# A change to a kernel

A Trainium2 kernel in raw Bass. Each change is traced through the code before it is run; then its result is given, and at the end why.

## The inputs

From the reference program:

~~~python
kernel_name = 'mk_xattn_ffn_d1_seqx_r4_3e3110'
~~~

The reference program's inputs, by name, type and shape:

~~~text
x: float32 [1, 2048, 256]
ctx_1024: float32 [1, 1601, 256]
L0_xattn_Wq: float32 [256, 256]
L0_xattn_bq: float32 [256]
L0_xattn_Wk: float32 [256, 256]
L0_xattn_bk: float32 [256]
L0_xattn_Wv: float32 [256, 256]
L0_xattn_bv: float32 [256]
L0_xattn_Wo: float32 [256, 256]
L0_xattn_bo: float32 [256]
L0_ffn_W_in: float32 [256, 1024]
L0_ffn_b_in: float32 [1024]
L0_ffn_W_out: float32 [1024, 256]
L0_ffn_b_out: float32 [256]
~~~

## The kernel

This version passes the check below. Parts that the changes do not touch are left out, as marked.

~~~python
import concourse.bass as bass
from concourse import mybir
from contextlib import ExitStack
import numpy as np
T = 2048
TC = 1601
D = 256
FF = 1024
NA, NB = 128, 16
NS, NG, NJ = 64, 16, 4
NM = 32
TOPK = int(2 * np.log(T))
AF = TC // NB
AP = 112
def shape_tables():
    a, b = np.arange(NA), np.arange(NB)
    F = np.zeros((NA, NS, 2))
    for s in range(NS):
        F[:, s, 0] = np.cos(2 * np.pi * ((s * a) % NA) / NA)
        F[:, s, 1] = -np.sin(2 * np.pi * ((s * a) % NA) / NA)
    F[:, 0, 1] = 1.0 - 2.0 * (a % 2)
    U = np.zeros((NS, NM, NB, 2))
    V = np.zeros((NS, NM, NB, 2))
# ... lines 24 to 44 left out
    P = V * (sign / D)[:, :, None, None]
    rows = [AF + 1 if x < TC - AF * NB else AF for x in range(NB)]
    ind = np.stack([F[0:rows[x]].sum(0) for x in range(NB)], 1)
    EK = np.zeros((2, NA, NS, 2))
# ... lines 49 to 53 left out
    def by_row(x):
        return x.reshape(NG, NJ, NM, 32).transpose(1, 2, 0, 3).reshape(128, -1)
    out = {
        "F": F.reshape(NA, 128),
        "IN1": np.tile(ind[:, 1].reshape(1, 128), (128, 1)),
        "IN0": np.tile(ind[:, 0].reshape(1, 128), (128, 1)),
        "IND": ind.reshape(NG, 128).T,
        "BO": np.concatenate([np.tile([float(NA), 0.0], NB), np.zeros(96)])[:, None],
# ... lines 62 to 65 left out
        "G": np.concatenate([np.tile(np.eye(NG), (NJ, 1)), np.zeros((64, NG))], 0),
# ... lines 67 to 82 left out
def build(nc, x, ctx_in, wqT, wkT, wvT, wo, winT, wout, cols, rows, tabf, tabi, tabr, turn, out, at):
    f32, bf16, f16 = mybir.dt.float32, mybir.dt.bfloat16, mybir.dt.float16
    ALU, ACT, AX = mybir.AluOpType, mybir.ActivationFunctionType, mybir.AxisListType
    MAGIC = 12582912.0
    YS = 2048.0
    TAKEN = -3.3e38
    NCONST = 384 + tabr.shape[1]
    es = ExitStack()
    with es:
        SL = 4096
        arena = es.enter_context(nc.sbuf_tensor("arena", [128, 9 * SL], f32))
        def slot(n, cols=SL, skip=0):
            return arena[:, n * SL + skip:n * SL + skip + cols]
        xs = slot(0)
        cx = slot(1)
        xh = slot(2)
        xt = slot(3)
        BU = slot(4, 2048).rearrange("p (g c) -> p g c", g=NG)
        MIX = slot(4, 2048, 2048).rearrange("p (g c) -> p g c", g=NG)
        ct = slot(5)
        yn = slot(6)
        qt = slot(7)
        wraw = slot(8)
        H = arena[:, 1 * SL:5 * SL].rearrange("p (f t) -> p f t", f=8)
# ... lines 107 to 111 left out
        def sb(name, shape, dt=f32):
            return es.enter_context(nc.sbuf_tensor(name, shape, dt))
        tabs = sb("tabs", [128, NCONST])
        def tb(name, p=128):
            return tabs[0:p, at[name][0]:at[name][1]]
        def tb3(name):
            return tb(name).rearrange("p (g c) -> p g c", g=NG)
        wqT_s = slot(6, 514).rearrange("p (h n) -> p h n", h=2)
        wkT_s, wvT_s, wo_s = (slot(6, 512, 514 + 512 * i).rearrange("p (h n) -> p h n", h=2) for i in range(3))
# ... lines 121 to 143 left out
        def small(n, p=128):
            sq[0] += n
            return sm[0:p, sq[0] - n:sq[0]]
        eps, one, posM, negM, mhalf, ve = *(small(1) for _ in range(5)), small(4)
        ucol, bqbk, bsum, cshift = small(2), small(2), small(1), small(1)
        st = small(96).rearrange("p (b k) -> p b k", b=NB)
        mv = small(32).rearrange("p (b k) -> p b k", b=NB)
        sd, rs, nt, nmr = small(16), small(16), small(16), small(16)
        warm = small(2)
        ab, m32, ex, above, eq, tied, pre = small(16), small(32), small(32), small(32), small(32), small(32), small(32)
        mean, thr = m32[:, 16:32], small(2)
        negmx, zr, rz, eqrow, neq = (small(1) for _ in range(5))
        m16 = small(16, NB)
        v16, exv, eqv = small(16), small(16), small(16)
        cand = scr[0:NB, 2, 0:256]
        left = scr[0:NB, 2, 256:256 + 128]
        left2 = scr[:, 2, 512:512 + 256]
        r1, r2 = small(16), small(16)
        wx, wm, wom = small(8), small(8), small(8)
        gf, rf, bnd, wg, rwg = small(8), small(8), small(8), small(1), small(1)
        ss1, ss2 = small(8), small(8)
        ym, hm, am, yb, hb = small(5), small(20), small(1), small(1), small(1)
        ysc, yrho, hsc, sc1, sc2 = small(1), small(1), small(1), small(8), small(1)
        a1, a2 = small(1, 1), small(1, 1)
        ones = sb("ones", [128, 128])
        inv = sb("inv", [1, 128])
        identb = sb("identb", [128, 128], f16)
        ps = es.enter_context(nc.psum_tensor("ps", [128, 8, 512], f32))
        def sem(name):
            return es.enter_context(nc.semaphore(name))
        names = ("ld_F ld_in ld_turn ld_wqk ld_tab ld_wv ld_win ld_wout ld_col ld_row "
                 "pe dve_link act_link pool_const ind_ready ind0_ready x2b_ready nz_ready "
                 "xh_a xh_d qt_ready wqk_ready qc_ready ucol_ready bb_ready cb_ready ss1_ready ss2_ready wini_ready win_ready woui_ready woutq_ready wvo_ready bvo_ready bvb_ready gram_a gram_d ab_ready own_ready "
                 "mean_ready shift_ready wide_zero cand_ready v16_ready ex_ready eq_ready zr_ready rz_ready pre_ready wn_ready "
                 "vh_ready mix_a mix_d os_a os_d tr_a x2_ready sd_ready "
                 "var_ready rs_ready y_a y_d yt_ready am_ready sc1_ready winq_ready "
                 "wom_ready wg_ready gf_ready rf_ready yu_a yu_d yhi_p yrho_ready yq_ready h_ready hm_ready hsc_ready "
                 "yq_scale hi_p hi_a n_a n_d lo_d of_a o_d o_p o_last out_done ct_ready ones_ready pool_chain iv_a x2_p y_p xt_a identb_ready").split()
        S = {n: sem(n) for n in names}
        ld_ctx = [sem(f"ld_ctx{i}") for i in range(5)]
        ld_xs = [sem(f"ld_x{i}") for i in range(4)]
        order = []
        order += [("HT", 0)] + [("CD", i) for i in range(8)] + [("GG", 0), ("GG", 1), ("SM", 0)]
        order += [("KP", i) for i in range(4)] + [("XD", i) for i in range(4)] + [("KP", 4), ("KP", 5)]
        order += [("XD", i) for i in range(4, 8)] + [("CB", 0), ("WVO", 0), ("BVO", 0), ("KP", 6), ("KP", 7)]
        order += [("VP", i) for i in range(4)]
        order += [("WG1", 0), ("GR", 0), ("WG2", 0), ("GR", 1), ("UU", 0), ("VP", 4), ("UU", 1), ("IN", 0), ("VP", 5), ("IN", 1)]
        order += [("VP", 6), ("ME", 0), ("TM", 0), ("SH", 0), ("VP", 7), ("VP", 8), ("BC", 0)]
        order += [("VP", 9), ("VP", 10), ("EQ", 0), ("VP", 11), ("VP", 12), ("EE", 0), ("WB", 0), ("WB", 1), ("VP", 13), ("VP", 14)]
        order += [("OO", i) for i in range(4)] + [("VP", 15)] + [("OO", i) for i in range(4, 8)] + [("TR", 0), ("TR", 1)]
        for i in range(6):
            order += [("IV", i), ("TR", i + 2)]
        order += [("IV", 6), ("IV", 7), ("HT", 1)] + [("HT", 3)] * (1 - len(order) % 2)
        order += [("TY", i) for i in range(4)] + [("HT", 2)] + [("TY", i) for i in range(4, 8)] + [("AM", 0)]
        order += [("M1", i) for i in range(32)] + [("HM", 0)] + [("M2", i) for i in range(8)]
        nth = {u: n for n, u in enumerate(order)}
        emptied = {
            "HT": lambda i: [],
            "CD": lambda i: [(S["ct_ready"], i + 1)],
            "GG": lambda i: [(S["wqk_ready"], i + 1), (S["qc_ready"], i + 1)],
            "SM": lambda i: [(S["ucol_ready"], 1)],
            "CB": lambda i: [(S["cb_ready"], 1)],
            "XD": lambda i: [(S["xt_a"], i + 1)],
            "KP": lambda i: [(S["qt_ready"], i + 1)],
            "GR": lambda i: [(S["gram_a"], i + 1), (S["gram_d"], i + 1)],
            "WVO": lambda i: [(S["wvo_ready"], 1)],
            "BVO": lambda i: [(S["bvo_ready"], 1)],
            "UU": lambda i: [(S["ab_ready"], i + 1)],
            "VP": lambda i: [(S["vh_ready"], i + 1 + (i > 0))],
            "IN": lambda i: [(S["own_ready"], i + 1)],
            "ME": lambda i: [(S["mean_ready"], 1)],
            "EE": lambda i: [(S["mix_a"], 1), (S["mix_d"], 1)],
            "SH": lambda i: [(S["shift_ready"], 1)],
            "WG1": lambda i: [(S["wg_ready"], 1)],
            "WG2": lambda i: [(S["gf_ready"], 1)],
            "WB": lambda i: [(S["winq_ready"], i + 1)],
            "TM": lambda i: [(S["cand_ready"], 1)],
            "BC": lambda i: [(S["v16_ready"], 1)],
            "EQ": lambda i: [(S["pre_ready"], 1)],
            "OO": lambda i: [(S["os_a" if i % 2 == 0 else "os_d"], i // 2 + 1)],
            "TR": lambda i: [(S["tr_a"], i + 1)],
            "IV": lambda i: [iv_emptied(i)],
            "TY": lambda i: [(S["yt_ready"], i + 1)],
            "AM": lambda i: [(S["yq_scale"], 1)],
            "M1": lambda i: [(S["h_ready"], i // 2 + 1 if i < 2 * PAIRS else i + 1 - PAIRS)],
            "HM": lambda i: [(S["hsc_ready"], 1)],
            "M2": lambda i: [stored(i)],
        }
        POOL_SUMS = (4,)
        def added(i):
            by_pool = sum(k <= i for k in POOL_SUMS)
            return (S["x2_p"], by_pool) if i in POOL_SUMS else (S["x2_ready"], i + 1 - by_pool)
        def iv_emptied(i):
            return (S["iv_a"], sum(k <= i for k in POOL_SUMS)) if i in POOL_SUMS else added(i)
        Y_BLOCKS = {"y_a": (0, 1, 4, 5, 8, 9, 12, 13), "y_p": (2, 3, 6, 7, 10, 11, 14, 15)}
        def y_done(*blocks):
            counts = [(k, sum(b <= max(blocks) for b in own)) for k, own in Y_BLOCKS.items() if set(own) & set(blocks)]
            return [(S[k], n) for k, n in counts]
        PAIRS = 13
        POOL_FINALS = (5,)
        ACT_HIGHS = (4, 7, 10, 13, 14, 15)
        POOL_HIGHS = tuple(n for n in range(16) if n not in ACT_HIGHS)
        STORES = (0, 1, 2, 3, 4, 6, 5)
        def piece(h, n):
            return h[:, n % 8, 1024 * (n // 8):1024 * (n // 8) + 1024]
        def low_piece(n):
            f, c = n % 8, n // 8
            return (Hlo5 if f < 4 else Hlo8)[:, f % 4, 1024 * c:1024 * c + 1024]
        def hidden_done(n):
            return n + 1 if n < PAIRS else 2 * n + 2 - PAIRS
        def high_done(n):
            by_act = sum(k <= n for k in ACT_HIGHS)
            return (S["hi_a"], by_act) if n in ACT_HIGHS else (S["hi_p"], n + 1 - by_act)
        def stored(i):
            by_pool = sum(k <= i for k in POOL_FINALS)
            return (S["o_p"], by_pool) if i in POOL_FINALS else (S["o_d"], i + 1 - by_pool)
        def bank(stage, i):
            return ps[:, nth[stage, i] % 8, :]
        def filled(eng, stage, i):
            eng.wait_ge(S["pe"], nth[stage, i] + 1)
        def take_bank(pe, stage, i):
            n = nth[stage, i]
            if n >= 8:
                prev, k = order[n - 8]
                for s, v in emptied[prev](k):
                    pe.wait_ge(s, v)
            return bank(stage, i)
        block = es.enter_context(nc.Block())
        @block.sync
        def _(sp):
# ... lines 274 to 277 left out
            for i in range(4):
                sp.dma_start(xs[:, 1024 * i:1024 * i + 1024], x[i]).then_inc(ld_xs[i], 16)
                if i == 1:
                    sp.dma_start(tabs[:, 128:384], tabi).then_inc(S["ld_in"], 16)
# ... lines 282 to 288 left out
            for i in STORES:
                sp.wait_ge(*stored(i))
                sp.dma_start(out[i], xs[:, 512 * i:512 * i + 512]).then_inc(S["out_done"], 16)
            sp.wait_ge(S["o_last"], 1)
            sp.dma_start(out[7, :, 0:256], xs[:, 3584:3840]).then_inc(S["out_done"], 16)
            sp.wait_ge(S["out_done"], 9 * 16)
        def reciprocal_root(e, lo, hi, chain, first):
            r, n_, w = rs[:, lo:hi], nt[:, lo:hi], mv[:, lo:hi, 1]
            chain(first)
            chain(e.scalar_tensor_tensor(out=n_, in0=w, scalar=1e-5, in1=r, op0=ALU.add, op1=ALU.mult))
            chain(e.scalar_tensor_tensor(out=n_, in0=n_, scalar=-0.5, in1=r, op0=ALU.mult, op1=ALU.mult))
            chain(e.scalar_tensor_tensor(out=r, in0=n_, scalar=1.5, in1=r, op0=ALU.add, op1=ALU.mult))
            return e.scalar_tensor_tensor(out=nmr[:, lo:hi], in0=mv[:, lo:hi, 0], scalar=-1.0, in1=r,
                                          op0=ALU.mult, op1=ALU.mult)
        @block.gpsimd
        def _(pool):
            g = nc.gpsimd
            chained = [0]
            def chain(ins_):
                chained[0] += 1
                ins_.then_inc(S["pool_chain"], 1)
                pool.wait_ge(S["pool_chain"], chained[0])
            g.memset(ones[:], 1.0).then_inc(S["ones_ready"], 1)
            pool.wait_ge(S["ones_ready"], 1)
            g.memset(one, 1.0)
            g.memset(inv[:], 1.0 / 32767.0)
# ... lines 315 to 321 left out
            g.memset(MIX, 0.0).then_inc(S["nz_ready"], 1)
            pool.wait_ge(S["ld_in"], 16)
            i4 = indr[:].rearrange("p (s b r) -> p s b r", b=NB, r=2)
            g.tensor_copy(i4, tb("IN1").rearrange("p (s r) -> p s r", r=2).unsqueeze(2).to_broadcast([128, NS, NB, 2]))\
             .then_inc(S["ind0_ready"], 1)
            pool.wait_ge(S["ind0_ready"], 1)
            g.tensor_copy(i4[:, :, 0, :], tb("IN0").rearrange("p (s r) -> p s r", r=2)).then_inc(S["ind_ready"], 1)
            pool.wait_ge(S["ld_tab"], 16)
            g.tensor_copy(identb[:], tb("I")).then_inc(S["identb_ready"], 1)
            win3 = wraw[:, 0:2048].rearrange("p (f d) -> p f d", f=8)
            wou3 = wraw[:, 2048:4096].rearrange("p (f d) -> p f d", f=8)
            pool.wait_ge(S["ss1_ready"], 1)
            for f in range(8):
                ins_ = g.tensor_scalar(wint[:, f, :], win3[:, f, :], ss1[:, f:f + 1], 1.0, ALU.mult, ALU.mult)
            ins_.then_inc(S["wini_ready"], 1)
            pool.wait_ge(S["wini_ready"], 1)
            g.tensor_copy(winq_t, wint).then_inc(S["win_ready"], 1)
            pool.wait_ge(S["ss2_ready"], 1)
            pool.wait_ge(S["win_ready"], 1)
            for f in range(8):
                ins_ = g.tensor_scalar(wint[:, f, :], wou3[:, f, :], ss2[:, f:f + 1], 1.0, ALU.mult, ALU.mult)
            ins_.then_inc(S["woui_ready"], 1)
            pool.wait_ge(S["woui_ready"], 1)
            g.tensor_copy(woutq[:], wint).then_inc(S["woutq_ready"], 1)
            x3 = xs.rearrange("p (b d) -> p b d", b=NB)
            y3 = yn.rearrange("p (b d) -> p b d", b=NB)
            for n, i in enumerate(POOL_SUMS):
                pool.wait_ge(S["iv_a"], n + 1)
                g.tensor_tensor(xs[:, 512 * i:512 * i + 512], scr[:, n, 0:512], xs[:, 512 * i:512 * i + 512], ALU.add).then_inc(S["x2_p"], 1)
            def normalise(n):
                pool.wait_ge(S["rs_ready"], n + 3)
                for b in Y_BLOCKS["y_p"]:
                    if b // 8 == n:
                        g.tensor_scalar(y3[:, b, :], x3[:, b, :], rs[:, b:b + 1], nmr[:, b:b + 1], ALU.mult, ALU.add).then_inc(S["y_p"], 1)
            yt3 = qt.rearrange("p (h t) -> p h t", h=2)
            def y_high(c):
                pool.wait_ge(S["yt_ready"], 2 * c + 2)
                g.tensor_scalar(yhi[:, :, 512 * c:512 * c + 512], yt3[:, :, 512 * c:512 * c + 512], YS, 1.0, ALU.mult, ALU.mult)\
                 .then_inc(S["yhi_p"], 1)
            def high(n):
                pool.wait_ge(S["h_ready"], hidden_done(n))
                g.tensor_scalar(piece(Hhi, n), piece(H, n), gf[:, n % 8:n % 8 + 1], 1.0, ALU.mult, ALU.mult).then_inc(S["hi_p"], 1)
            def biased(q):
                qs = slice(4 * q, 4 * q + 4)
                g.tensor_tensor(x3[:, qs, :], x3[:, qs, :], rowv[:, D:2 * D].unsqueeze(1).to_broadcast([128, 4, D]), ALU.add)\
                 .then_inc(S["x2b_ready"], 1)
            normalise(0)
            y_high(0)
            normalise(1)
            y_high(1)
            pool.wait_ge(S["yq_ready"], 3)
            y_high(2)
            y_high(3)
            pool.wait_ge(S["gf_ready"], 1)
            pool.wait_ge(S["ld_row"], 16)
            pool.wait_ge(S["yt_ready"], 8)
            for k, n in enumerate(POOL_HIGHS):
                if 1 <= k <= 4:
                    biased(k - 1)
                if k == 4:
                    pool.wait_ge(S["yu_a"], 4)
                    pool.wait_ge(S["yhi_p"], 4)
                high(n)
            def final(k):
                i = POOL_FINALS[k]
                pool.wait_ge(S["of_a"], k + 1)
                g.tensor_tensor(xs[:, 512 * i:512 * i + 512], fin[:, k, :], xs[:, 512 * i:512 * i + 512], ALU.add).then_inc(S["o_p"], 1)
            pool.wait_ge(S["x2b_ready"], 4)
            for k in range(len(POOL_FINALS)):
                final(k)
        def windows(w):
            return bass.AP(tensor=w.tensor, offset=w.offset + 1, ap=[list(w.ap[0]), [4, 4], [1, 4], [1, NB]])
        def wide_rows(part):
            return wide[:, part, :].rearrange("p (x l b r) -> p r x l b", x=4, l=4, r=2)[:, part]
        def kernel_rows(j, lag):
            return MIX[32 * j:32 * j + 32, :, 32 * j:32 * j + 32].rearrange("p g (x b r) -> p x g b r", x=4, r=2)[:, :, :, 3 - lag, :]
        def spectrum_rows(j, lag):
            o = bank("EE", 0)[32 * lag:32 * lag + 32, :]
            return o.rearrange("p (x g j r) -> p x g j r", x=4, g=NG, j=NJ)[:, :, :, j, :]
        def spectrum(h, q):
            return cx[:, h * 2048:(h + 1) * 2048].rearrange("p (b s r) -> p b s r", b=NB, r=2)[:, :, 16 * q:16 * q + 16]
        def spread(buf, h, bq):
            v = buf[:, h * 2048:(h + 1) * 2048].rearrange("p (s b r) -> p b s r", b=NB, r=2)
            return v[:, 4 * bq:4 * bq + 4]
        @block.scalar
        def _(act):
            a = nc.scalar
            linked = [0]
            def link(ins_):
                linked[0] += 1
                ins_.then_inc(S["act_link"], 1)
                act.wait_ge(S["act_link"], linked[0])
# ... lines 414 to 417 left out
            for i in range(8):
                filled(act, "CD", i)
                a.copy(spread(ct, i % 2, i // 2), bank("CD", i).rearrange("p (b s r) -> p b s r", b=4, r=2)).then_inc(S["ct_ready"], 1)
            x3 = xs.rearrange("p (b d) -> p b d", b=NB)
            xh3 = xh.rearrange("p (b d) -> p b d", b=NB)
            y3 = yn.rearrange("p (b d) -> p b d", b=NB)
            def normalise_x(k):
                act.wait_ge(S["var_ready"], k + 1)
                a.activation(sd[:, 8 * k:8 * k + 8], mv[:, 8 * k:8 * k + 8, 1], ACT.Sqrt, bias=eps).then_inc(S["sd_ready"], 1)
                act.wait_ge(S["rs_ready"], k + 1)
                for b in range(8 * k + 4, 8 * k + 8):
                    ins_ = a.activation(xh3[:, b, :], x3[:, b, :], ACT.Identity, bias=nmr[:, b:b + 1], scale=rs[:, b:b + 1])
                ins_.then_inc(S["xh_a"], 1)
            for h in range(2):
                filled(act, "GG", h)
                a.copy(wqk[:, h, :], bank("GG", h)[:, 0:256]).then_inc(S["wqk_ready"], 1)
            for h in range(2):
                a.mul(vbc[:, h, :], bank("GG", h)[:, 256:257].to_broadcast([128, 128]), 1.0 / D).then_inc(S["qc_ready"], 1)
            normalise_x(0)
            def x_spectrum(*units):
                for i in units:
                    filled(act, "XD", i)
                    a.copy(spread(xt, i % 2, i // 2), bank("XD", i).rearrange("p (b s r) -> p b s r", b=4, r=2)).then_inc(S["xt_a"], 1)
            x_spectrum(0, 1, 2, 3)
            normalise_x(1)
            x_spectrum(4, 5, 6, 7)
            filled(act, "WVO", 0)
            a.copy(wvo[:].rearrange("p h n -> p (h n)"), bank("WVO", 0)).then_inc(S["wvo_ready"], 1)
            filled(act, "BVO", 0)
            a.copy(bvo[:], bank("BVO", 0)[:, 0:D]).then_inc(S["bvo_ready"], 1)
            for i in range(2):
                filled(act, "GR", i)
                for j in (0, 1):
                    q = slice(32 * j, 32 * j + 32)
                    ins_ = a.copy(gram[q, 8 * i:8 * i + 8, :],
                                  bank("GR", i).rearrange("p (g c) -> p g c", g=8)[q, :, q])
                ins_.then_inc(S["gram_a"], 1)
# ... lines 455 to 457 left out
            act.wait_ge(S["shift_ready"], 1)
            a.activation(ex, m32, ACT.Exp, bias=negmx).then_inc(S["ex_ready"], 1)
            a.activation(exv[:, 0:TOPK], v16[:, 0:TOPK], ACT.Exp, bias=negmx, accum_out=zr).then_inc(S["zr_ready"], 1)
            filled(act, "EE", 0)
            act.wait_ge(S["nz_ready"], 1)
            act.wait_ge(S["rz_ready"], 1)
            for lag in (0, 1):
                for j in range(NJ):
                    ins_ = a.mul(kernel_rows(j, lag), spectrum_rows(j, lag), rz[32 * j:32 * j + 32])
            ins_.then_inc(S["mix_a"], 1)
            for i in range(2):
                filled(act, "WB", i)
                a.copy(winq[:, i, :], bank("WB", i).bitcast(f16)).then_inc(S["winq_ready"], 1)
            for i in range(0, 8, 2):
                filled(act, "OO", i)
                a.copy(spectrum(0, i // 2), bank("OO", i).rearrange("p (s b r) -> p b s r", b=NB, r=2)).then_inc(S["os_a"], 1)
            a.activation(warm[:, 0:1], one, ACT.Sqrt)
            def transposed(*units):
                for i in units:
                    filled(act, "TY", i)
                    y = bank("TY", i).rearrange("p (h t) -> p h t", h=2)
                    a.copy(qt.rearrange("p (h t) -> p h t", h=2)[:, :, 256 * i:256 * i + 256], y).then_inc(S["yt_ready"], 1)
            def normalise(n):
                act.wait_ge(S["rs_ready"], n + 3)
                for b in Y_BLOCKS["y_a"]:
                    if b // 8 == n:
                        a.activation(y3[:, b, :], x3[:, b, :], ACT.Identity, bias=nmr[:, b:b + 1], scale=rs[:, b:b + 1]).then_inc(S["y_a"], 1)
            def turned(i):
                filled(act, "TR", i)
                a.copy(ct[:, 512 * i:512 * i + 512], bank("TR", i)).then_inc(S["tr_a"], 1)
            def deviation(n):
                act.wait_ge(S["var_ready"], n + 3)
                a.activation(sd[:, 8 * n:8 * n + 8], mv[:, 8 * n:8 * n + 8, 1], ACT.Sqrt, bias=eps).then_inc(S["sd_ready"], 1)
            def taken(n):
                filled(act, "IV", POOL_SUMS[n])
                a.copy(scr[:, n, 0:512], bank("IV", POOL_SUMS[n])).then_inc(S["iv_a"], 1)
            for i in range(6):
                turned(i)
            taken(0)
            turned(6)
            turned(7)
            deviation(0)
            normalise(0)
            transposed(0, 1)
            deviation(1)
            transposed(2, 3)
            normalise(1)
            transposed(4, 5, 6, 7)
            yt3 = qt.rearrange("p (h t) -> p h t", h=2)
            def y_round(c):
                a.mul(n16[:, c, :].rearrange("p (h t) -> p h t", h=2), yt3[:, :, 512 * c:512 * c + 512], ysc).then_inc(S["yu_a"], 1)
            a.activation(warm[:, 1:2], one, ACT.Gelu)
            act.wait_ge(S["yq_scale"], 1)
            a.mul(n16[:, 0, 512:1024], yt3[:, 1, 0:512], ysc).then_inc(S["yu_a"], 1)
            y_round(1)
            y_round(2)
            act.wait_ge(S["sc1_ready"], 1)
            def gelu(n, k=0, count=2):
                c, f = n // 8, n % 8
                t0 = 1024 * c + 512 * k
                b0 = nth["M1", 2 * n + k] % 8
                filled(act, "M1", 2 * n + k + count - 1)
                a.activation(H[:, f, t0:t0 + 512 * count], ps[:, b0:b0 + count, :].rearrange("p n c -> p (n c)"), ACT.Gelu,
                             bias=colv[:, 6 + f:7 + f], scale=sc1[:, f:f + 1]).then_inc(S["h_ready"], 1)
            def high(n):
                act.wait_ge(S["h_ready"], hidden_done(n))
                a.mul(piece(Hhi, n), piece(H, n), gf[:, n % 8:n % 8 + 1]).then_inc(S["hi_a"], 1)
            for n in range(PAIRS):
                gelu(n)
                if n == 1:
# ... lines 528 to 539 left out
            def rounded(n):
                if n >= 8:
                    act.wait_ge(S["lo_d"], n - 7)
                a.mul(n16[:, n % 8, :], piece(H, n), hsc).then_inc(S["n_a"], 1)
            def descaled(k):
                i = POOL_FINALS[k]
                act.wait_ge(S["gf_ready"], 1)
                filled(act, "M2", i)
                a.mul(fin[:, k, :], bank("M2", i), sc2).then_inc(S["of_a"], 1)
# ... lines 549 to 554 left out
            act.wait_ge(S["o_last"], 2)
            act.dma_start(out[7, :, 256:512], xs[:, 3840:4096]).then_inc(S["out_done"], 16)
        @block.vector
        def _(dve):
            v = nc.vector
            linked = [0]
            def link(ins_):
                linked[0] += 1
                ins_.then_inc(S["dve_link"], 1)
                dve.wait_ge(S["dve_link"], linked[0])
            x3 = xs.rearrange("p (b d) -> p b d", b=NB)
            xh3 = xh.rearrange("p (b d) -> p b d", b=NB)
            def vproj(*units):
                for i in units:
                    filled(dve, "VP", i)
                    v.scalar_tensor_tensor(out=xh[:, 256 * i:256 * i + 256], in0=bvo[:], scalar=tb("IND")[:, i:i + 1],
                                           in1=bank("VP", i)[:, 0:256], op0=ALU.mult, op1=ALU.add).then_inc(S["vh_ready"], 1)
            def normalise_x(k):
                dve.wait_ge(S["sd_ready"], k + 1)
                reciprocal_root(v, 8 * k, 8 * k + 8, link, v.reciprocal(rs[:, 8 * k:8 * k + 8], sd[:, 8 * k:8 * k + 8])).then_inc(S["rs_ready"], 1)
                for b in range(8 * k, 8 * k + 4):
                    ins_ = v.tensor_scalar(xh3[:, b, :], x3[:, b, :], mv[:, b, 0:1], rs[:, b:b + 1], ALU.subtract, ALU.mult)
                ins_.then_inc(S["xh_d"], 1)
# ... lines 578 to 582 left out
            def statistics_x(*chunks):
                for i in chunks:
                    dve.wait_ge(ld_xs[i], 16)
                    for b in range(4 * i, 4 * i + 4):
                        ins_ = v.bn_stats(st[:, b, :], x3[:, b, :])
                    if i % 2:
                        link(ins_)
                        for b in range(4 * i - 4, 4 * i + 4):
                            ins_ = v.bn_aggr(mv[:, b, :], st[:, b, :])
                        ins_.then_inc(S["var_ready"], 1)
            def weighted(*units):
                for i in units:
                    h, c = i % 2, i // 2
                    filled(dve, "KP", i)
                    v.scalar_tensor_tensor(out=qt[:, h * 2048 + c * 512:h * 2048 + c * 512 + 512], in0=indr[:, 512 * c:512 * c + 512],
                                           scalar=ucol[:, h:h + 1], in1=bank("KP", i), op0=ALU.mult, op1=ALU.add)\
                     .then_inc(S["qt_ready"], 1)
# ... lines 600 to 634 left out
            vproj(0)
            dve.wait_ge(S["vh_ready"], 1)
            v.scalar_tensor_tensor(out=xh[:, 0:256], in0=rowv[:, 0:D], scalar=tb("BO"), in1=xh[:, 0:256],
                                   op0=ALU.mult, op1=ALU.add).then_inc(S["vh_ready"], 1)
            vproj(1, 2, 3)
            def gram_rows(i):
                filled(dve, "GR", i)
                for j in (2, 3):
                    q, c = slice(32 * j, 32 * j + 32), slice(32 * j - 64, 32 * j - 32)
                    ins_ = v.tensor_copy(gram[q, 8 * i:8 * i + 8, :],
                                         bank("GR", i).rearrange("p (g c) -> p g c", g=8)[q, :, c])
                ins_.then_inc(S["gram_d"], 1)
            def powers(h):
                gs = slice(8 * h, 8 * h + 8)
                filled(dve, "UU", h)
                link(v.tensor_tensor(pr1[:, gs], bank("UU", h)[:, 0:256].rearrange("p (g c) -> p g c", g=8), tb3("U")[:, gs], ALU.mult))
                link(v.tensor_reduce(ab[:, gs], pr1[:, gs], AX.X, ALU.add))
                v.tensor_tensor(pr2[:, gs], tb3("P")[:, gs], ab[:, gs].unsqueeze(2).to_broadcast([128, 8, 32]), ALU.mult)\
                 .then_inc(S["ab_ready"], 1)
            def owned(h):
                filled(dve, "IN", h)
                o = own[:, 256 * h:256 * h + 256]
                link(v.tensor_tensor(o.rearrange("s (g c) -> s g c", g=8), bank("IN", h)[0:NS, 0:256].rearrange("s (g c) -> s g c", g=8),
                                     tb("G", NS)[:, 8 * h:8 * h + 8].unsqueeze(2).to_broadcast([NS, 8, NM]), ALU.mult))
                v.tensor_reduce(ins[:, h, :], o.rearrange("s (g c) -> s c g", g=8), AX.X, ALU.add).then_inc(S["own_ready"], 1)
# ... lines 660 to 683 left out
            v.tensor_tensor(cand.rearrange("p (k i) -> p k i", k=NB), m16.unsqueeze(1).to_broadcast([NB, NB, NB]),
                            tb("DK", NB).rearrange("p (k i) -> p k i", k=NB), ALU.mult).then_inc(S["cand_ready"], 1)
            filled(dve, "SH", 0)
            v.tensor_copy(m32[:, 0:16], bank("SH", 0)[:, 0:NB]).then_inc(S["shift_ready"], 1)
# ... lines 688 to 722 left out
            for lag in (2, 3):
                for j in range(NJ):
                    ins_ = v.tensor_scalar(kernel_rows(j, lag), spectrum_rows(j, lag), rz[32 * j:32 * j + 32], None, ALU.mult)
            ins_.then_inc(S["mix_d"], 1)
            vproj(13, 14)
            for i in range(1, 8, 2):
                if i == 5:
                    vproj(15)
                filled(dve, "OO", i)
                v.tensor_copy(spectrum(1, i // 2), bank("OO", i).rearrange("p (s b r) -> p b s r", b=NB, r=2)).then_inc(S["os_d"], 1)
            y3 = yn.rearrange("p (b d) -> p b d", b=NB)
            def residual(i):
                filled(dve, "IV", i)
                v.tensor_tensor(xs[:, 512 * i:512 * i + 512], bank("IV", i), xs[:, 512 * i:512 * i + 512], ALU.add)\
                 .then_inc(S["x2_ready"], 1)
            def statistics(i):
                dve.wait_ge(*added(i))
                for b in (2 * i, 2 * i + 1):
                    ins_ = v.bn_stats(st[:, b, :], x3[:, b, :])
                return ins_
            def spreads(n):
                for b in range(8 * n, 8 * n + 8):
                    ins_ = v.bn_aggr(mv[:, b, :], st[:, b, :])
                ins_.then_inc(S["var_ready"], 1)
            def roots(n):
                q = slice(8 * n, 8 * n + 8)
                dve.wait_ge(S["sd_ready"], n + 3)
                reciprocal_root(v, 8 * n, 8 * n + 8, link, v.reciprocal(rs[:, q], sd[:, q])).then_inc(S["rs_ready"], 1)
            def largest(k):
                for s_, n in y_done(*range(4 * k, 4 * k + 4)):
                    dve.wait_ge(s_, n)
                return v.tensor_reduce(ym[:, k:k + 1], yn[:, 1024 * k:1024 * k + 1024], AX.X, ALU.max, apply_absolute_value=True)
            for i in range(4):
                residual(i)
                last = statistics(i)
            link(last)
            spreads(0)
            residual(5)
            statistics(5)
            roots(0)
            statistics(4)
            for i in (6, 7):
                residual(i)
                last = statistics(i)
            link(last)
            spreads(1)
            largest(0)
            roots(1)
            largest(1)
            largest(2)
            link(largest(3))
            link(v.reduce_max(am, ym, AX.X))
            v.tensor_scalar(ydiag, tb("I"), am, 1.0 / 32767.0, ALU.mult, ALU.mult).then_inc(S["am_ready"], 1)
            filled(dve, "AM", 0)
            link(v.reduce_max(yb, bank("AM", 0)[:, 0:128], AX.X))
            v.reciprocal(ysc, yb).then_inc(S["yq_scale"], 1)
            v.tensor_scalar(yrho, yb, YS, None, ALU.mult).then_inc(S["yrho_ready"], 1)
            dve.wait_ge(S["yq_scale"], 1)
            dve.wait_ge(S["yt_ready"], 2)
            yt3 = qt.rearrange("p (h t) -> p h t", h=2)
            v.tensor_scalar(n16[:, 0, 0:512], yt3[:, 0, 0:512], ysc, None, ALU.mult).then_inc(S["yu_d"], 1)
            dve.wait_ge(S["yrho_ready"], 1)
            def y_low(c, *halves):
                n3 = n16[:, c, :].rearrange("p (h t) -> p h t", h=2)
                for hs in halves:
                    v.scalar_tensor_tensor(out=ylo[:, hs, 512 * c:512 * c + 512], in0=n3[:, hs], scalar=yrho, in1=yhi[:, hs, 512 * c:512 * c + 512],
                                           op0=ALU.mult, op1=ALU.subtract).then_inc(S["yq_ready"], 1)
            dve.wait_ge(S["yhi_p"], 1)
            dve.wait_ge(S["yu_d"], 1)
# ... lines 792 to 800 left out
            for n in range(PAIRS):
                dve.wait_ge(S["h_ready"], n + 1)
                v.tensor_reduce(hm[:, n:n + 1], piece(H, n), AX.X, ALU.max, apply_absolute_value=True)
                if n == 1:
                    dve.wait_ge(S["yu_a"], 4)
                    dve.wait_ge(S["yhi_p"], 4)
                    y_low(3, slice(0, 2))
            for i in range(PAIRS, 32 - PAIRS):
                n, k = PAIRS + (i - PAIRS) // 2, (i - PAIRS) % 2
                dve.wait_ge(S["h_ready"], i + 1)
                ins_ = v.tensor_reduce(hm[:, i:i + 1], piece(H, n)[:, 512 * k:512 * k + 512], AX.X, ALU.max, apply_absolute_value=True)
            link(ins_)
            link(v.reduce_max(am, hm, AX.X))
            v.tensor_scalar(hdiag, tb("I"), am, 1.0 / 32767.0, ALU.mult, ALU.mult).then_inc(S["hm_ready"], 1)
            filled(dve, "HM", 0)
            link(v.reduce_max(hb, bank("HM", 0)[:, 0:128], AX.X))
# ... lines 817 to 822 left out
            def low(n):
                f = n % 8
                dve.wait_ge(*high_done(n))
                dve.wait_ge(S["n_a"], n + 1)
                v.scalar_tensor_tensor(out=low_piece(n), in0=n16[:, n % 8, :], scalar=rf[:, f:f + 1], in1=piece(Hhi, n),
                                       op0=ALU.mult, op1=ALU.subtract).then_inc(S["lo_d"], 1)
            def final(i):
                filled(dve, "M2", i)
                v.scalar_tensor_tensor(out=xs[:, 512 * i:512 * i + 512], in0=bank("M2", i), scalar=sc2,
                                       in1=xs[:, 512 * i:512 * i + 512], op0=ALU.mult, op1=ALU.add)\
                 .then_inc(S["o_d"], 1)
            for n in range(16):
# ... lines 835 to 842 left out
            for c0 in (0, 256):
                q = slice(3584 + c0, 3840 + c0)
                v.scalar_tensor_tensor(out=xs[:, q], in0=bank("M2", 7)[:, c0:c0 + 256], scalar=sc2, in1=xs[:, q],
                                       op0=ALU.mult, op1=ALU.add).then_inc(S["o_last"], 1)
        @block.tensor
        def _(pe):
            t = nc.tensor
            F = tb("F")
            def done(ins_):
                ins_.then_inc(S["pe"], 1)
            def keep_clock(i, n):
                o = take_bank(pe, "HT", i)
                for _ in range(n):
                    last = t.matmul(o[:, 0:256], ones[:].bitcast(bf16)[:, 0:128], ones[:].bitcast(bf16), start=True, stop=True)
                done(last)
# ... lines 858 to 860 left out
            def ctx_forward(i, ks):
                bq, h = i // 2, i % 2
                for k in ks:
                    b = 4 * bq + k
                    last = t.matmul(bank("CD", i)[:, 128 * k:128 * k + 128], cx[0:AP, 256 * b + 128 * h:256 * b + 128 * h + 128],
                                    F[0:AP, :], start=True, stop=True)
                return last
# ... lines 868 to 891 left out
            def weigh(*units):
                for i in units:
                    h, c = i % 2, i // 2
                    o = take_bank(pe, "KP", i)
                    for k in range(2):
                        last = t.matmul(o, wqk[:, k, 128 * h:128 * h + 128], ct[:, 2048 * k + 512 * c:2048 * k + 512 * c + 512],
                                        start=(k == 0), stop=(k == 1))
                    done(last)
            def x_forward(*units):
                for i in units:
                    bq, h = i // 2, i % 2
                    if h == 0:
                        pe.wait_ge(S["xh_a" if bq % 2 else "xh_d"], bq // 2 + 1)
                    o = take_bank(pe, "XD", i)
                    for k in range(4):
                        b = 4 * bq + k
                        last = t.matmul(o[:, 128 * k:128 * k + 128], xh[:, 256 * b + 128 * h:256 * b + 128 * h + 128],
                                        F, start=True, stop=True)
                    done(last)
            def vproj(*units):
                for i in units:
                    o = take_bank(pe, "VP", i)
                    for k in range(2):
                        c0 = 2048 * k + 128 * i
                        last = t.matmul(o[:, 0:256], ct[:, c0:c0 + 128], wvo[:, k, :], start=(k == 0), stop=(k == 1))
                    done(last)
# ... lines 918 to 946 left out
            def gramian(i):
                pe.wait_ge(S["qt_ready"], 4 * i + 4)
                o = take_bank(pe, "GR", i)
                for m in range(8):
                    for k in range(2):
                        for j in (0, 64):
                            c0 = 2048 * k + 128 * (8 * i + m) + j
                            last = t.matmul(o[j:j + 64, 64 * m:64 * m + 64], qt[:, c0:c0 + 64], xt[:, c0:c0 + 64],
                                            start=(k == 0), stop=(k == 1))
                done(last)
            def second_step(i):
                pe.wait_ge(S["gram_a"], i + 1)
                pe.wait_ge(S["gram_d"], i + 1)
                o = take_bank(pe, "UU", i)
                for m in range(8):
                    for j in (0, 64):
                        last = t.matmul(o[j:j + 64, 32 * m:32 * m + 32], BU[j:j + 64, 8 * i + m, j:j + 64],
                                        gram[j:j + 64, 8 * i + m, :], start=True, stop=True)
                done(last)
            pe.wait_ge(S["wom_ready"], 1)
            o = take_bank(pe, "WG1", 0)
            done(t.transpose(o[0:1, 0:128], wg, tb("I")))
            gramian(0)
            pe.wait_ge(S["wg_ready"], 1)
            o = take_bank(pe, "WG2", 0)
            done(t.matmul(o[:, 0:1], ones[0:1, :], a1, start=True, stop=True))
            gramian(1)
            pe.wait_ge(S["ld_turn"], 16)
# ... lines 975 to 977 left out
            def sum_bins(h):
                pe.wait_ge(S["ab_ready"], h + 1)
                o = take_bank(pe, "IN", h)
                done(t.matmul(o[0:NS, 0:256], tb("J"), pr2[:, 8 * h:8 * h + 8].rearrange("p g c -> p (g c)"), start=True, stop=True))
            sum_bins(0)
            vproj(5)
# ... lines 984 to 987 left out
            for h in range(2):
                for r in range(2):
                    last = t.matmul(o[:, 0:NB], tb("FR", NS)[:, 128 * r:128 * r + 128], ins[:, h, r:NM:2],
                                    start=(h == 0 and r == 0), stop=(h == 1 and r == 1))
            done(last)
            pe.wait_ge(S["mean_ready"], 1)
            o = take_bank(pe, "TM", 0)
            done(t.transpose(o[0:NB, 0:128], mean, tb("I")))
            o = take_bank(pe, "SH", 0)
            done(t.matmul(o[:, 0:NB], tb("SH"), mean, start=True, stop=True))
            vproj(7, 8)
            pe.wait_ge(S["cand_ready"], 1)
            o = take_bank(pe, "BC", 0)
            done(t.matmul(o[:, 0:256], ones[0:NB, :], cand, start=True, stop=True))
            vproj(9, 10)
            pe.wait_ge(S["eq_ready"], 1)
            o = take_bank(pe, "EQ", 0)
            t.matmul(o[:, 0:1], tb("LS"), eqrow, start=True, stop=True)
            done(t.matmul(o[:, 1:2], tb("L"), eqrow, start=True, stop=True))
            vproj(11, 12)
            o = take_bank(pe, "EE", 0)
            for part, kernel_ in enumerate(("ER", "EI")):
                pe.wait_ge(S["wn_ready"], part + 1)
                for x in range(4):
                    last = t.matmul(o[:, 384 - 128 * x:512 - 128 * x], wide[:, part, 128 * x:128 * x + 128], tb(kernel_),
                                    start=(part == 0 and x == 0), stop=(part == 1 and x == 3))
            done(last)
# ... lines 1015 to 1018 left out
                for f in range(8):
                    last = t.transpose(o[:, 128 * f:128 * f + 128], winq_t[:, f, 128 * h:128 * h + 128], identb[:])
                done(last)
            vproj(13, 14)
            def attend(*units):
                for i in units:
                    q, h = i // 2, i % 2
                    pe.wait_ge(S["vh_ready"], 4 * q + 5)
                    pe.wait_ge(S["mix_a"], 1)
                    pe.wait_ge(S["mix_d"], 1)
                    o = take_bank(pe, "OO", i)
                    for m in range(4):
                        g = 4 * q + m
                        last = t.matmul(o[:, 128 * m:128 * m + 128], xh[:, 256 * g + 128 * h:256 * g + 128 * h + 128], MIX[:, g, :],
                                        start=True, stop=True)
                    done(last)
            def turn(i):
                o = take_bank(pe, "TR", i)
                for m in range(2):
                    for h in range(2):
                        c0 = 2048 * h + 128 * (2 * i + m)
                        last = t.transpose(o[:, 256 * m + 128 * h:256 * m + 128 * h + 128], cx[:, c0:c0 + 128], tb("I"))
                done(last)
            def inverse(i):
                pe.wait_ge(S["tr_a"], i + 1)
                done(t.matmul(take_bank(pe, "IV", i), tb("FT"), ct[:, 512 * i:512 * i + 512], start=True, stop=True))
            attend(0, 1, 2, 3)
            vproj(15)
            attend(4, 5, 6, 7)
            pe.wait_ge(S["os_a"], 4)
            pe.wait_ge(S["os_d"], 4)
            turn(0)
            turn(1)
            for i in range(6):
                inverse(i)
                turn(i + 2)
            inverse(6)
            inverse(7)
            keep_clock(1, 18)
            if ("HT", 3) in nth:
                keep_clock(3, 1)
            def transpose_y(*units):
                for i in units:
                    for s_, n in y_done(2 * i, 2 * i + 1):
                        pe.wait_ge(s_, n)
                    o = take_bank(pe, "TY", i)
                    for h in range(2):
                        for m in range(2):
                            b = 2 * i + m
                            last = t.transpose(o[:, 256 * h + 128 * m:256 * h + 128 * m + 128],
                                               yn[:, 256 * b + 128 * h:256 * b + 128 * h + 128], tb("I"))
                    done(last)
            def hidden_high(n, k):
                c, f = 2 * (n // 8) + k, n % 8
                o = take_bank(pe, "M1", 2 * n + k)
                pe.wait_ge(S["yhi_p"], c + 1)
                for h in range(2):
                    t.matmul(o, winq[:, h, 128 * f:128 * f + 128], yhi[:, h, 512 * c:512 * c + 512], start=(h == 0), stop=False)
            def hidden_low(n, k):
                c, f = 2 * (n // 8) + k, n % 8
                for h in range(2):
                    pe.wait_ge(S["yq_ready"], c + 2 if c else h + 1)
                    last = t.matmul(bank("M1", 2 * n + k), winq[:, h, 128 * f:128 * f + 128], ylo[:, h, 512 * c:512 * c + 512],
                                    start=False, stop=(h == 1))
                return last
            transpose_y(0, 1, 2, 3)
# ... lines 1085 to 1091 left out
            o = take_bank(pe, "AM", 0)
            done(t.matmul(o[:, 0:128], ones[:], ydiag, start=True, stop=True))
            hidden_high(3, 0)
            for n in range(4):
# ... lines 1096 to 1102 left out
            for n in range(4, 16):
                for k in range(2):
                    hidden_high(n, k)
                    done(hidden_low(n, k))
            def product(n, part, start=False, stop=False, tokens=range(8)):
                c, f = n // 8, n % 8
                for k in tokens:
                    t0 = 128 * (8 * c + k)
                    o = bank("M2", 4 * c + k // 2)
                    last = t.matmul(o[:, 256 * (k % 2):256 * (k % 2) + 256], part[:, f, t0:t0 + 128] if part is Hhi else
                                    part[:, f % 4, t0:t0 + 128], woutq[:, f, :], start=(start and k % 2 == 0), stop=(stop and k % 2 == 1))
                return last
            def high_products(n, tokens=range(8)):
                pe.wait_ge(*high_done(n))
                if n % 8 == 0:
                    for i in range(4):
                        take_bank(pe, "M2", n // 2 + i)
                return product(n, Hhi, start=(n % 8 == 0), tokens=tokens)
            def low_products(n):
                pe.wait_ge(S["lo_d"], n + 1)
                return product(n, Hlo5 if n % 8 < 4 else Hlo8)
            def last_products(n):
                pe.wait_ge(*high_done(n))
                pe.wait_ge(S["lo_d"], n + 1)
                for k in range(0, 8, 2):
                    product(n, Hhi, tokens=(k, k + 1))
                    done(product(n, Hlo8, stop=True, tokens=(k, k + 1)))
            pe.wait_ge(S["woutq_ready"], 1)
            high_products(0)
# ... lines 1132 to 1156 left out
def kernel(x, ctx_1024, L0_xattn_Wq, L0_xattn_bq, L0_xattn_Wk, L0_xattn_bk, L0_xattn_Wv, L0_xattn_bv,
# ... lines 1158 to 1160 left out
    def cols(v):
        return np.asarray(v).reshape(-1, 128).T
    def halves(w):
        return np.asarray(w).reshape(2, 128, -1).transpose(1, 0, 2)
# ... lines 1165 to 1182 left out
    aps = {k: nc.dram_tensor(k + "_dram", v.shape, mybir.dt.from_np(v.dtype), kind="ExternalInput").ap()
           for k, v in arrays.items()}
    out = nc.dram_tensor("out_dram", (8, NA, 2 * D), mybir.dt.float32, kind="ExternalOutput").ap()
# ... lines 1186 to 1189 left out
~~~

## The check

Each version is built for the chip and then run in the instruction-level simulator with its race detector on. The run must end, and the outputs must be finite and agree with the reference within bounds. A version can fail by a data race, a semaphore race, a deadlock, NaN or inf, wrong values, a read of memory that it has not written, or a refusal by the build. The simulator fills memory that was never written with NaN and refuses most reads of bytes that still belong to an earlier tile. The race detector takes semaphore waits and drains, with what follows from them, as order. Queue order serves between TensorE's matmuls and transposes, except in the row-tile case below; on another engine it does not order a compute instruction's write after an earlier compute instruction's read, whatever the distance. It also counts as data races, when nothing orders them, two engines on one PSUM bank and 32-partition quadrant, reads included; two matmuls from different row tiles of one tiling mode into one bank and quadrant; and two Pool instructions in which different Q7 cores both read or both write the same 16 partitions, the cores being counted from each operand's start partition. A wait on an engine's compute instruction covers its earlier compute instructions. Most reads of SBUF or PSUM bytes last written under another tensor's name are refused, padding included.

## Change 1, to the kernel above

~~~diff
--- before.py
+++ after.py
@@ -175,7 +175,7 @@
                  "pe dve_link act_link pool_const ind_ready ind0_ready x2b_ready nz_ready "
                  "xh_a xh_d qt_ready wqk_ready qc_ready ucol_ready bb_ready cb_ready ss1_ready ss2_ready wini_ready win_ready woui_ready woutq_ready wvo_ready bvo_ready bvb_ready gram_a gram_d ab_ready own_ready "
                  "mean_ready shift_ready wide_zero cand_ready v16_ready ex_ready eq_ready zr_ready rz_ready pre_ready wn_ready "
-                 "vh_ready mix_a mix_d os_a os_d tr_a x2_ready sd_ready "
+                 "vh_ready mix_a mix_d os_a os_d tr_a x2_ready x2_a iv_stats sd_ready "
                  "var_ready rs_ready y_a y_d yt_ready am_ready sc1_ready winq_ready "
                  "wom_ready wg_ready gf_ready rf_ready yu_a yu_d yhi_p yrho_ready yq_ready h_ready hm_ready hsc_ready "
                  "yq_scale hi_p hi_a n_a n_d lo_d of_a o_d o_p o_last out_done ct_ready ones_ready pool_chain iv_a x2_p y_p xt_a identb_ready").split()
@@ -222,7 +222,7 @@
             "EQ": lambda i: [(S["pre_ready"], 1)],
             "OO": lambda i: [(S["os_a" if i % 2 == 0 else "os_d"], i // 2 + 1)],
             "TR": lambda i: [(S["tr_a"], i + 1)],
-            "IV": lambda i: [iv_emptied(i)],
+            "IV": lambda i: iv_emptied(i),
             "TY": lambda i: [(S["yt_ready"], i + 1)],
             "AM": lambda i: [(S["yq_scale"], 1)],
             "M1": lambda i: [(S["h_ready"], i // 2 + 1 if i < 2 * PAIRS else i + 1 - PAIRS)],
@@ -230,11 +230,15 @@
             "M2": lambda i: [stored(i)],
         }
         POOL_SUMS = (4,)
+        PE_SUMS = (6, 7)
         def added(i):
             by_pool = sum(k <= i for k in POOL_SUMS)
             return (S["x2_p"], by_pool) if i in POOL_SUMS else (S["x2_ready"], i + 1 - by_pool)
         def iv_emptied(i):
-            return (S["iv_a"], sum(k <= i for k in POOL_SUMS)) if i in POOL_SUMS else added(i)
+            if i in PE_SUMS:
+                k = sum(j <= i for j in PE_SUMS)
+                return [(S["x2_a"], k)]
+            return [(S["iv_a"], sum(k <= i for k in POOL_SUMS)) if i in POOL_SUMS else added(i)]
         Y_BLOCKS = {"y_a": (0, 1, 4, 5, 8, 9, 12, 13), "y_p": (2, 3, 6, 7, 10, 11, 14, 15)}
         def y_done(*blocks):
             counts = [(k, sum(b <= max(blocks) for b in own)) for k, own in Y_BLOCKS.items() if set(own) & set(blocks)]
@@ -350,6 +354,8 @@
                 g.tensor_tensor(xs[:, 512 * i:512 * i + 512], scr[:, n, 0:512], xs[:, 512 * i:512 * i + 512], ALU.add).then_inc(S["x2_p"], 1)
             def normalise(n):
                 pool.wait_ge(S["rs_ready"], n + 3)
+                if n:
+                    pool.wait_ge(S["x2_a"], 2)
                 for b in Y_BLOCKS["y_p"]:
                     if b // 8 == n:
                         g.tensor_scalar(y3[:, b, :], x3[:, b, :], rs[:, b:b + 1], nmr[:, b:b + 1], ALU.mult, ALU.add).then_inc(S["y_p"], 1)
@@ -479,6 +485,8 @@
                     a.copy(qt.rearrange("p (h t) -> p h t", h=2)[:, :, 256 * i:256 * i + 256], y).then_inc(S["yt_ready"], 1)
             def normalise(n):
                 act.wait_ge(S["rs_ready"], n + 3)
+                if n:
+                    act.wait_ge(S["x2_a"], 2)
                 for b in Y_BLOCKS["y_a"]:
                     if b // 8 == n:
                         a.activation(y3[:, b, :], x3[:, b, :], ACT.Identity, bias=nmr[:, b:b + 1], scale=rs[:, b:b + 1]).then_inc(S["y_a"], 1)
@@ -494,12 +502,17 @@
             for i in range(6):
                 turned(i)
             taken(0)
+            def summed(i):
+                act.wait_ge(S["iv_stats"], PE_SUMS.index(i) + 1)
+                a.copy(xs[:, 512 * i:512 * i + 512], bank("IV", i)).then_inc(S["x2_a"], 1)
             turned(6)
             turned(7)
             deviation(0)
             normalise(0)
             transposed(0, 1)
             deviation(1)
+            summed(6)
+            summed(7)
             transposed(2, 3)
             normalise(1)
             transposed(4, 5, 6, 7)
@@ -761,10 +774,12 @@
             statistics(5)
             roots(0)
             statistics(4)
-            for i in (6, 7):
-                residual(i)
-                last = statistics(i)
-            link(last)
+            for i in PE_SUMS:
+                filled(dve, "IV", i)
+                v.bn_stats(st[:, 2 * i, :], bank("IV", i)[:, 0:256])
+                last = v.bn_stats(st[:, 2 * i + 1, :], bank("IV", i)[:, 256:512])
+                last.then_inc(S["iv_stats"], 1)
+            dve.wait_ge(S["iv_stats"], 2)
             spreads(1)
             largest(0)
             roots(1)
@@ -1040,8 +1055,11 @@
                         last = t.transpose(o[:, 256 * m + 128 * h:256 * m + 128 * h + 128], cx[:, c0:c0 + 128], tb("I"))
                 done(last)
             def inverse(i):
+                o = take_bank(pe, "IV", i)
+                if i in PE_SUMS:
+                    t.matmul(o, tb("I"), xs[:, 512 * i:512 * i + 512], start=True, stop=False)
                 pe.wait_ge(S["tr_a"], i + 1)
-                done(t.matmul(take_bank(pe, "IV", i), tb("FT"), ct[:, 512 * i:512 * i + 512], start=True, stop=True))
+                done(t.matmul(o, tb("FT"), ct[:, 512 * i:512 * i + 512], start=(i not in PE_SUMS), stop=True))
             attend(0, 1, 2, 3)
             vproj(15)
             attend(4, 5, 6, 7)
~~~

### Trace

1. The diff, hunk by hunk.
 - Names: two semaphores, `x2_a` and `iv_stats`.
 - `emptied["IV"]`: now calls `iv_emptied(i)` with no added list.
 - `PE_SUMS = (6, 7)`; `iv_emptied` returns lists and gives `x2_a` for 6 and 7.
 - Pool `normalise`: for n = 1 it waits `x2_a` ≥ 2.
 - ACT `normalise`: the same wait.
 - ACT `summed(i)`: copies the IV bank to `xs[:, 512*i:...]`, called after `deviation(1)`.
 - DVE: `residual`/`statistics` for 6 and 7 become `bn_stats` straight from PSUM, with `iv_stats`.
 - PE `inverse`: `take_bank` moves up; for 6 and 7 an identity matmul on `xs` opens the group.

2. Bank numbers. Counting `order`: 12 units through `SM`, 31 through `KP` 7, 35 through `VP` 3, 45 through `IN` 1, 52 through `BC`, 62 through `VP` 14, 71 through `OO` 7. So `TR` 0 is unit 71, `TR` 1 is 72, and the loop gives IV0 73, TR2 74, IV1 75, TR3 76, IV2 77, TR4 78, IV3 79, TR5 80, IV4 81, TR6 82, IV5 83, TR7 84. Length is then 85, odd, so no `("HT", 3)` is added: IV6 85 (bank 5), IV7 86 (bank 6), HT1 87. Then TY0-3 are 88-91, HT2 92, TY4-7 93-96, AM 97, M1 starts at 98, even as `gelu` needs.

3. Return types. `for s, v in emptied[prev](k)` needs a list of pairs. `iv_emptied(6)` gives `[(x2_a, 1)]`, `iv_emptied(7)` gives `[(x2_a, 2)]`, `iv_emptied(4)` gives `[(iv_a, 1)]`, `iv_emptied(5)` gives `[(x2_ready, 5)]`. The DVE now increments `x2_ready` for residuals 0, 1, 2, 3, 5: exactly 5. The remaining users of `added` are statistics 0-5. No printed wait asks for `x2_ready` 6 or 7.

4. Does the PE read `xs` chunks 12-15 after they are loaded? `t.matmul(o, tb("I"), xs[:, 512 * i:512 * i + 512], ...)` has no wait of its own for `ld_xs[3]`. The DVE waits `ld_xs[3]` in `statistics_x`, then `var_ready` 2, then `normalise_x(1)` produces `xh_d`/`xh_a` 2, and `x_forward` waits for these at units 4 to 7. That chain precedes unit 85. `tb("I")` is already the operand of the `TR` transposes. The bytes are written and ordered.

5. The accumulation group. For i = 6, `take_bank` waits on unit 77 (IV2): `x2_ready` 3. The identity matmul starts with start=True, stop=False in bank 5; then `tr_a` ≥ 7; then the `FT` matmul with start=False, stop=True. Nothing else goes into bank 5 between them, so the bits stay set and the second adds, as the Trainium skill's PSUM page states for a matmul without the first flag. All 512 columns and 128 partitions agree. Both operands pairs are fp32, 512 columns fill one bank. `done` counts only the second matmul, so `pe` numbering is intact. The sum is x plus the inverse transform, the same value that `residual` formed. For i = 0 to 5 `start` is True, unchanged.

6. Is the moved `take_bank` a deadlock risk? IV7 (86) waits on TR4 (78): `tr_a` 5. HT1 (87) waits on IV3: `x2_ready` 4. ACT does `turned(0..5)`, `taken(0)` (IV4, unit 81), `turned(6)`, `turned(7)`; TR6 and TR7 are issued before IV6. No cycle.

7. DVE part. `filled(dve, "IV", 6)` waits `pe` ≥ 86. Then `bn_stats` reads columns 0:256 to `st[:, 12, :]` and 256:512 to `st[:, 13, :]`; for 7, rows 14 and 15. Each has one PSUM input, legal for VectorE. Could the lost `link(last)` leave `spreads(1)` reading unfinished `st`? `dve.wait_ge(S["iv_stats"], 2)` waits on the last `bn_stats`, and that covers earlier DVE instructions, statistics 5 and 4 included. Blocks 8 to 15 are all complete before `bn_aggr`.

8. Bank conflict between DVE and ACT? ACT `summed(6)` waits `iv_stats` ≥ 1, so the DVE has finished bank 5; `summed(7)` waits 2. TY4 (93) takes bank 5 after `x2_a` 1, TY5 (94) takes bank 6 after `x2_a` 2. As ACT waited for the DVE, those also cover the DVE reads. No two engines overlap in either bank.

9. Writing `xs` over the PE's read. ACT's copy writes the very columns that the identity matmul read. `iv_stats` follows the `pe` count, so the PE has finished. Earlier readers of these columns, ACT and DVE in `normalise_x(1)`, signalled `xh_a`/`xh_d` to the PE, which precedes the same chain; queue order alone is not relied on.

10. New readers of the copied rows. Pool `normalise(1)` reads blocks 10, 11, 14, 15: 10 and 11 come from DVE residual 5, covered by `rs_ready` 4; 14 and 15 by `x2_a` 2. ACT `normalise(1)` reads 8, 9, 12, 13: 8 and 9 were written by Pool and `statistics(4)` waited `x2_p` before `rs_ready`; 12 and 13 are ACT's own writes, covered by its explicit `x2_a` wait. Pool's `biased(3)` comes after `normalise(1)` and after `yt_ready` 8, so the reads of x are finished too. The later DVE `final` code is partly left out; it is unchanged, and Pool's bias updates already follow `x2_a`.

11. Whole cycle check. ACT: `deviation(0)` needs `var_ready` 3 from `spreads(0)`; `normalise(0)` needs `rs_ready` 3; `transposed(0, 1)` needs TY0 and TY1, which need `y_a`, `y_p` of blocks 0-3 and Pool's `normalise(0)`, none touching `x2_a`. `deviation(1)` needs `var_ready` 4, after `iv_stats` 2. So `summed(6)` and `summed(7)` proceed at once. DVE `largest(0)` needs only blocks 0-3, and `roots(1)` needs `sd_ready` 4 from `deviation(1)`. Pool's `y_high(0)` needs `yt_ready` 2, made before `summed`. TY2 and TY3 need blocks 4-7 only. TY4 comes after; it needs `x2_a` 1, already due by then. Nothing waits backwards.

12. Weighing. The riskiest access is ACT's copy into `xs` from a bank read by the DVE and columns read by the PE; `act.wait_ge(S["iv_stats"], PE_SUMS.index(i) + 1)` closes both. The semaphore waits of this change are monotone, each counted from one engine. The small remaining doubt lies in left-out lines that might use the old counts. The forecast is a pass.

Verdict before the run: it passes the check (chance of passing: 88 in 100).

### Result

The version passed the check. It also gave the right result on a Trainium2 chip.

## Why change 1 passed

A near version failed with a data race:

~~~text
PsumBankConflict: PSUM bank conflict (core 0): DVE READ(ps) and the earlier Activation READ(ps) both use PSUM bank 5, partitions 0-31, and nothing orders them: the earlier instruction is Activation instruction #69 and engine DVE is only synchronized with Activation instructions through #68.
Prior Instruction I-306 : ACT TensorCopy wait:S[pe]>=86 out=[dt.float32@arena_set+3072:[[36864, 128], [1, 512]]] in=[dt.float32@ps_set+2560:[[4096, 128], [1, 512]]]  update:S[x2_a]++1
Current Instruction I-737 : DVE BNStats wait:S[pe]>=86 out=[dt.float32@sm_set+87:[[800, 128], [1, 6]]] in=[dt.float32@ps_set+2560:[[4096, 128], [1, 256]]] 
~~~

From that version to this one:

~~~diff
--- before.py
+++ after.py
@@ -238,5 +238,5 @@
             if i in PE_SUMS:
                 k = sum(j <= i for j in PE_SUMS)
-                return [(S["x2_a"], k), (S["iv_stats"], k)]
+                return [(S["x2_a"], k)]
             return [(S["iv_a"], sum(k <= i for k in POOL_SUMS)) if i in POOL_SUMS else added(i)]
         Y_BLOCKS = {"y_a": (0, 1, 4, 5, 8, 9, 12, 13), "y_p": (2, 3, 6, 7, 10, 11, 14, 15)}
@@ -355,5 +355,6 @@
             def normalise(n):
                 pool.wait_ge(S["rs_ready"], n + 3)
-                pool.wait_ge(S["x2_a"], 2 * n)
+                if n:
+                    pool.wait_ge(S["x2_a"], 2)
                 for b in Y_BLOCKS["y_p"]:
                     if b // 8 == n:
@@ -485,5 +486,6 @@
             def normalise(n):
                 act.wait_ge(S["rs_ready"], n + 3)
-                act.wait_ge(S["x2_a"], 2 * n)
+                if n:
+                    act.wait_ge(S["x2_a"], 2)
                 for b in Y_BLOCKS["y_a"]:
                     if b // 8 == n:
@@ -502,14 +504,14 @@
             taken(0)
             def summed(i):
-                filled(act, "IV", i)
+                act.wait_ge(S["iv_stats"], PE_SUMS.index(i) + 1)
                 a.copy(xs[:, 512 * i:512 * i + 512], bank("IV", i)).then_inc(S["x2_a"], 1)
             turned(6)
             turned(7)
             deviation(0)
-            summed(6)
             normalise(0)
-            summed(7)
             transposed(0, 1)
             deviation(1)
+            summed(6)
+            summed(7)
             transposed(2, 3)
             normalise(1)
~~~

The easiest place to break is PSUM bank 5, which holds IV unit 6 (unit 85). Once the PE reaches `pe` ≥ 86, two engines want that bank on all 128 partitions: DVE for `bn_stats`, ACT for the copy back into `xs`.

Both only read. The check still counts two engines on one bank and quadrant as a conflict, and the Trainium skill's PSUM page says the chip raises `PSUM_COLLISION` for ScalarE and VectorE reads too.

The line that keeps it right is `act.wait_ge(S["iv_stats"], PE_SUMS.index(i) + 1)`. DVE increments `iv_stats` on the second `bn_stats` of each unit, and that wait also covers the first. So ACT enters bank 5 after DVE has left it, and bank 6 after count 2.

The near version had `filled(act, "IV", i)` there. The message shows the result: both instructions carry only `wait:S[pe]>=86`, ACT's TensorCopy writes at `arena_set+3072` (512 × 6) and reads `ps_set+2560` (bank 5), and nothing orders it with the BNStats.

The same wait lets `x2_a` alone free the bank for TY4 and TY5, because an `x2_a` count implies the DVE reads are over. Placing `summed` after `deviation(1)` adds no cycle: that call already needs `var_ready` 4, which follows `iv_stats` 2.

The trace in hindsight. The forecast was right. Step 8 decided it: it names the bank shared by DVE and ACT and closes it with the `iv_stats` wait, the line the near version lacked. The recounted numbers hold: IV6 is unit 85 in bank 5, IV7 is unit 86 in bank 6, and `x2_ready` reaches 5.

Step 9 is false in "ACT and DVE in `normalise_x(1)`" as readers of these columns. DVE there reads blocks 8 to 11; columns of units 6 and 7 are blocks 12 to 15, which only ACT normalises in that call. DVE reads them in `statistics_x`, and `var_ready` 2 orders that before `xh_a` 2, so the conclusion stands.

The pass settles the doubt about left-out lines for this check.

To carry over. When a PSUM bank and quadrant that one engine emptied gets a second reader on another engine, check that waits order one reader after the other, not only after the PE's count, since two reads of one bank and quadrant also conflict.
